# Masked multi-head attention followed by two adjacency-weighted mixing layers per graph

A Trainium2 kernel in raw Bass, and a series of changes to it. Each change is traced through the code, then its result is given.

The kernel processes 16 graphs of 512 nodes, with 48 attention slots per graph; while graph i attends, the same slots also mix graph i - 1 and prepare the first chunks of graph i + 1. PE makes scores, transposes and fp16 split products, act takes exponentials and high halves, dve does masking, statistics and low halves, pool does normalising products and residual sums, and SP issues the loads, packs and stores. Attention scores, turned probabilities and outputs have their own PSUM buffers, and all side work shares the three banks of `ps_side` in a fixed rotation. Each engine walks the same slot list in its own order, and counting semaphores such as `filled`, `emptied`, `masked` and `scored` order one engine against another. Of the phases, FIRST, SECOND, LAST and TAIL differ in which of the three kinds of work they contain, BODY contains the same kinds as SECOND, and FIRST also loads and converts the mixing weights.

## The inputs

The reference program's inputs, by name, type and shape:

~~~text
x: float32 [16, 512, 384]
adj: float32 [16, 512, 512]
L0_gnn_Wq: float32 [384, 384]
L0_gnn_bq: float32 [384]
L0_gnn_Wk: float32 [384, 384]
L0_gnn_bk: float32 [384]
L0_gnn_Wv: float32 [384, 384]
L0_gnn_bv: float32 [384]
L0_gnn_beta: float32 []
L1_gnn_Wl: float32 [2, 384, 384]
L1_gnn_bl: float32 [2, 384]
L1_gnn_Ws: float32 [2, 384, 384]
L1_gnn_bs: float32 [2, 384]
L1_gnn_Wr: float32 [2, 384, 384]
L1_gnn_br: float32 [2, 384]
L1_gnn_ln_w: float32 [2, 384]
L1_gnn_ln_b: float32 [2, 384]
~~~

## The kernel

This version passes the check below. Parts that the changes do not touch are left out, as marked.

~~~python
from contextlib import ExitStack
from math import sqrt
import concourse.bass as bass
from concourse import mybir
F32 = mybir.dt.float32
F16 = mybir.dt.float16
ALU = mybir.AluOpType
ACT = mybir.ActivationFunctionType
P = 128
B, N, D = 16, 512, 384
H = 12
HD = D // H
T = N // P
C = D // P
G = P // HD
UNITS = H * T
STEPS = UNITS // G
LAYERS = 2
PT_RING = 6
SP_RING = 3
W_SCALE = 16.0
SCORE_SCALE = 1.0 / (sqrt(HD) * W_SCALE * W_SCALE)
MASKED = -9000000000000000.0 / SCORE_SCALE
TEMPER = 1.0 / sqrt(D)
LN_EPS, CTX_EPS = 1e-5, 1e-12
BIG = 3.0e38
PACK = 16 * 3 * G
WQ, WK, WV = 0, 1, 2
BV, GAIN1, BETA1 = 0, 7, 8
SPLITS = ((0, 0), (0, 1), (1, 0))
def w_mix(layer, mat):
    return 3 + 3 * layer + mat
def b_mix(layer, mat):
    return 1 + 3 * layer + mat
PER = {"v": T, "qk": 2 * C, "h1": C, "xt": C, "gt": C, "u": LAYERS * T, "pr": LAYERS * 3 * T, "wt": LAYERS * T,
       "cx": LAYERS * T, "ot": C}
def side_work(attending, mixing, ahead, lagging=True):
    out = []
    if attending:
        out += [(0, "v", 0, 0), (1, "v", 0, 1), (3, "v", 0, 2), (5, "v", 0, 3), (6, "qk", 0, 4)]
        out += [(20, "ot", 0, 0), (36, "ot", 0, 1)]
    if lagging:
        out += [(3.5, "ot", -1, 2)]
    if mixing:
        for layer in range(LAYERS):
            s = 20 * layer
            out += [(7, "xt", -1, d) if layer == 0 else (25, "gt", -1, d) for d in range(C)]
            out += [(s + 8.5 + t, "u", -1, T * layer + t) for t in range(T)]
            out += [(s + 12 + p * 2 // 3, "pr", -1, 3 * T * layer + p) for p in range(3 * T)]
            out += [(s + 15 + t, "wt", -1, T * layer + t) for t in range(T)]
            out += [(s + 20 + t, "cx", -1, T * layer + t) for t in range(T)]
    if attending:
        out += [(8, "qk", 0, 5)]
    if ahead:
        out += [(18 + 3 * d / 4, "h1", 1, d) for d in range(C)]
        out += [(24, "qk", 1, 0), (24.5, "qk", 1, 1), (44, "qk", 1, 2), (46, "qk", 1, 3)]
    return sorted(out, key=lambda w: w[0])
def banks(work):
    table, last = {}, {}
    for r, (slot, kind, db, k) in enumerate(work):
        bank = (len(work) - 1 - r) % 3
        table[kind, db, k] = (bank, last.get(bank))
        last[bank] = (kind, db, k)
    return table, last
def build(nc, x, adj, weights, rows, cols, beta, out):
    ctx = ExitStack()
    with ctx:
        def sb(name, shape, dt=F32):
            return ctx.enter_context(nc.sbuf_tensor(name, shape, dt))
        def sem(name):
            return ctx.enter_context(nc.semaphore(name))
# ... lines 72 to 98 left out
        beta_t = sb("beta_t", [P, 2])
        ident = sb("ident", [P, P])
        tri = sb("tri", [P, 2, 2, P], F16)
        neg_max = sb("neg_max", [P, UNITS])
        z_att = sb("z_att", [P, UNITS])
        rz_att = sb("rz_att", [P, UNITS])
        u_stat = sb("u_stat", [P, 6, T])
        ln_st = sb("ln_st", [P, 4, T, 2, 6])
        ln_mv = sb("ln_mv", [P, 4, T, 2])
        ln_ve = sb("ln_ve", [P, 4, T])
        ln_rs = sb("ln_rs", [P, 4, T])
        minus_half = sb("minus_half", [P, T])
        ps_s = ctx.enter_context(nc.psum_tensor("ps_s", [P, 2, N], F32))
        ps_pt = ctx.enter_context(nc.psum_tensor("ps_pt", [P, 2, N], F32))
        ps_o = ctx.enter_context(nc.psum_tensor("ps_o", [P, N], F32))
        ps_side = ctx.enter_context(nc.psum_tensor("ps_side", [P, 3, N], F32))
# ... lines 115 to 137 left out
        adj_loaded = sem("adj_loaded")
        x2_saved = sem("x2_saved")
        stored = sem("stored")
        h1_hi = sem("h1_hi")
        qk_hi = sem("qk_hi")
        packed = [[sem(f"packed{w}{m}") for m in range(C)] for w in range(2)]
        xt_hi = sem("xt_hi")
        gt_hi = sem("gt_hi")
        gt_lo = sem("gt_lo")
        u_exp = sem("u_exp")
        u_weighted = sem("u_weighted")
        u_den = sem("u_den")
        u_inv = sem("u_inv")
        u_norm = sem("u_norm")
        u_diag = sem("u_diag")
        pr_hi = sem("pr_hi")
# ... lines 154 to 164 left out
        LN1, LN2, CTX0, CTX1 = range(4)
        NCONST = 4
        def later(i):
            return not isinstance(i, int) or i > 0
        def count(eng, value):
            return value if isinstance(value, int) else eng.to_reg(value)
        def nodes(t):
            return slice(P * t, P * t + P)
        def by_tile(dram, i):
            if isinstance(i, int):
                return dram[i].rearrange("(t p) d -> p t d", p=P)
            return dram[bass.ds(i, 1)].rearrange("o (t p) d -> p (o t) d", p=P)
        PRE, FIRST, SECOND, BODY, LAST, TAIL = "pre", "first", "second", "body", "last", "tail"
        WORK = {PRE: [(0, "h1", 1, d) for d in range(C)] + [(0, "qk", 1, k) for k in range(4)],
# ... lines 179 to 181 left out
        BEFORE = {FIRST: PRE, SECOND: FIRST, BODY: SECOND, LAST: BODY, TAIL: LAST}
        TABLE = {k: banks(w)[0] for k, w in WORK.items()}
        ENDS = {k: banks(w)[1] for k, w in WORK.items()}
        MIXING, AHEAD = (SECOND, BODY, LAST, TAIL), (FIRST, SECOND, BODY)
        def unit(i, n):
            if n >= 0:
                return (i, n) if isinstance(i, int) and i < B or not isinstance(i, int) else None
            return (i - 1, n + UNITS) if later(i) else None
        def bank_of(phase, kind, db, k):
            return TABLE[phase][kind, db, k][0]
        def pieces(phase, slot, kinds):
            return [w for w in WORK[phase] if int(w[0]) == slot and w[1] in kinds]
        STATS_SLOTS = (39, 40, 41, 43)
        MIX_WEIGHT_SLOTS = (3, 7, 11, 15, 19, 23)
        def stage_of(j):
            return j if j < 2 else 2 + j % 2
        def turn_of(j):
            return 1 if j < 2 else j // 2
        def staged(j):
            if j < 2:
                flat = pt[:, :, :].rearrange("p r n -> p (r n)")[:, j * C * D:(j + 1) * C * D]
            else:
                flat = (u_sb, adj_mix)[j % 2][:, :, :].rearrange("p t n -> p (t n)")[:, 0:C * D]
            return flat.rearrange("p (c d) -> p c d", c=C)
        block = ctx.enter_context(nc.Block())
        @block.tensor
        def _(pe):
            def take_bank(phase, i, kind, db, k):
                bank, before = TABLE[phase][kind, db, k]
                shift = 0
                if before is None and phase in BEFORE:
                    before, shift = ENDS[BEFORE[phase]].get(bank), -1
                if before is not None:
                    bk, bdb, bidx = before
                    pe.wait_ge(emptied[bk], PER[bk] * (i + bdb + shift) + bidx + 1)
                return ps_side[:, bank, :]
            def split_product(dst, left, right, chunks):
                last = None
                terms = [(c, a, b) for c in chunks for a, b in SPLITS]
                for n, (c, a, b) in enumerate(terms):
                    last = nc.tensor.matmul(dst, left(c, a), right(c, b), start=(n == 0),
                                            stop=(n == len(terms) - 1))
                return last
            def turn(dst, src, tiles):
                for j in tiles:
                    last = nc.tensor.transpose(dst[:, nodes(j)], src(j), ident[:, :])
                return last
            def piece(phase, i, kind, db, k):
# ... lines 230 to 238 left out
                elif kind == "qk":
                    pe.wait_ge(emptied["h1"], PER["h1"] * b + C)
                    last = split_product(dst, lambda c, a: w16[:, WQ + k % 2, c, a, nodes(k // 2)],
                                         lambda c, a: h1t[:, a, c, :], range(C))
                elif kind in ("h1", "xt", "gt"):
                    ln = {"h1": LN1, "xt": LN2, "gt": CTX0}[kind]
                    pe.wait_ge(ln_out[ln], T * b + T)
                    last = turn(dst, lambda j: xn[:, j, nodes(k)], range(T))
                elif kind == "u":
                    if layer == 0:
                        pe.wait_ge(emptied["xt"], PER["xt"] * b + C)
                    else:
                        pe.wait_ge(gt_hi, C * b + C)
                        pe.wait_ge(gt_lo, C * b + C)
                    last = split_product(dst, lambda c, a: ht[:, a, c, nodes(k % T)], lambda c, a: ht[:, a, c, :],
                                         range(C))
                elif kind == "pr":
                    mat, t = (k % (3 * T)) // T, k % T
                    if isinstance(b, int) and b == 0:
                        pe.wait_ge(w_lo, 9)
                    last = split_product(dst[:, 0:D], lambda c, a: ht[:, a, c, nodes(t)],
                                         lambda c, a: w16[:, w_mix(layer, mat), c, a, :], range(C))
                elif kind == "wt":
                    pe.wait_ge(u_norm, PER["u"] * b + k + 1)
                    last = turn(dst, lambda j: u_sb[:, k % T, nodes(j)], range(T))
                elif kind == "cx":
                    t = k % T
                    if t == 0:
                        pe.wait_ge(emptied["wt"], PER["wt"] * b + T * (layer + 1))
                        pe.wait_ge(wd_ready, 2 * (PER["wt"] * b + T * (layer + 1)))
                        pe.wait_ge(pr_hi, 2 * LAYERS * T * b + 2 * T * (layer + 1))
                        pe.wait_ge(pr_lo, 2 * LAYERS * T * b + 2 * T * (layer + 1))
                    terms = [(side, c) for c in range(T) for side in range(2)
# ... lines 272 to 279 left out
                else:
                    pe.wait_ge(o_t_ready, C * b + k + 1)
                    last = turn(dst, lambda j: o_t[:, nodes(j)], range(T))
                last.then_inc(filled[kind], 1)
            def side(phase, i, slot):
                for _, kind, db, k in pieces(phase, slot, PER):
                    piece(phase, i, kind, db, k)
            def scores(i, n):
                m, t, g = n // 16, n // 4 % 4, n % 4
                if n % 16 == 0:
                    for w in range(2):
                        pe.wait_ge(packed[w][m], PACK * (i + 1))
                if n >= 2 or later(i):
                    pe.wait_ge(masked, UNITS * i + n - 1)
                h = G * m + g
                nc.tensor.matmul(ps_s[:, n % 2, :], q_pack[:, h, nodes(t)], k_pack[:, h, :], start=True,
                                 stop=True).then_inc(scored, 1)
            def turn_probs(i, n):
                pe.wait_ge(exped, UNITS * i + n + 1)
                if n >= 2 or later(i):
                    pe.wait_ge(pt_ready, UNITS * i + n - 1)
                turn(ps_pt[:, n % 2, :], lambda j: sp[:, n % SP_RING, nodes(j)], range(T)).then_inc(p_turned, 1)
            def values(i, k):
                m, t = k // T, k % T
                pe.wait_ge(pt_ready, UNITS * i + G * k + G)
                if k == 0:
                    pe.wait_ge(emptied["v"], PER["v"] * i + T)
                if t == 0 and (m > 0 or later(i)):
                    pe.wait_ge(o_t_ready, C * i + m)
# ... lines 309 to 315 left out
            def iteration(phase, i):
                for n in range(UNITS):
                    if n == 2 and unit(i, n - 6):
                        values(i - 1, STEPS - 1)
                    if unit(i, n) and n + 1 < UNITS:
                        scores(i, n + 1)
                    elif phase in AHEAD:
                        scores(i + 1, 0)
                    side(phase, i, n)
                    if n % G == 2 and n > 2 and unit(i, n - 6):
                        values(i, (n - 6) // G)
                    if unit(i, n - 1):
                        turn_probs(*unit(i, n - 1))
# ... lines 329 to 339 left out
        def _(act):
            def exps(i, n):
                act.wait_ge(masked, UNITS * i + n + 1)
                nc.scalar.activation(sp[:, n % SP_RING, :], sp[:, n % SP_RING, :], ACT.Exp,
                                     bias=neg_max[:, n:n + 1], scale=-1.0,
                                     accum_out=z_att[:, n:n + 1]).then_inc(exped, 1)
            def take_probs(i, n):
                act.wait_ge(p_turned, UNITS * i + n + 1)
                if n >= PT_RING or later(i):
                    act.wait_ge(pv_done, STEPS * i + (n - PT_RING) // G + 1)
                nc.scalar.activation(pt[:, n % PT_RING, :], ps_pt[:, n % 2, :], ACT.Copy).then_inc(pt_ready, 1)
            def take_output(i, m):
                act.wait_ge(pv_done, STEPS * i + T * (m + 1))
                if m > 0 or later(i):
                    act.wait_ge(filled["ot"], C * i + m)
                nc.scalar.activation(o_t[:, :], ps_o[:, :], ACT.Copy).then_inc(o_t_ready, 1)
            def side(phase, i, slot):
                for _, kind, db, k in pieces(phase, slot, ("h1", "qk", "xt", "gt", "u", "pr", "wt")):
                    b = i + db
                    src = ps_side[:, bank_of(phase, kind, db, k), :]
                    if kind == "pr" and k % (3 * T) >= 2 * T:
                        continue
                    if kind not in ("u", "pr"):
                        act.wait_ge(filled[kind], PER[kind] * b + k + 1)
                    if kind == "h1":
                        nc.scalar.activation(h1t[:, 0, k, :], src, ACT.Relu).then_inc(h1_hi, 1)
                    elif kind == "xt":
                        nc.scalar.activation(ht[:, 0, k, :], src, ACT.Relu).then_inc(xt_hi, 1)
                    elif kind == "qk":
                        w, m = k % 2, k // 2
                        if m > 0:
                            act.wait_ge(packed[w][m - 1], PACK * (b + 1))
                        elif later(b):
                            act.wait_ge(packed[w][C - 1], PACK * b)
                        nc.scalar.activation(qk_split[:, w, 0, :], src, ACT.Identity,
                                             bias=col16[:, w, m:m + 1]).then_inc(qk_hi, 1)
                    elif kind == "gt":
                        if k > 1 or later(b):
                            act.wait_ge(gt_lo, C * b + max(k - 1, 0))
                            act.wait_ge(gt_hi, C * b + max(k - 1, 0))
                        nc.scalar.activation(hr[:, k % 2, :], src, ACT.Relu, bias=col_t[:, 3, k:k + 1],
                                             scale=col_t[:, 2, k:k + 1]).then_inc(emptied["gt"], 1)
                    elif kind == "u":
                        t = k % T
                        act.wait_ge(emptied["u"], PER["u"] * b + k + 1)
                        nc.scalar.activation(u_sb[:, t, :], u_sb[:, t, :], ACT.Exp, bias=u_stat[:, 0, t:t + 1],
                                             scale=-1.0, accum_out=u_stat[:, 1, t:t + 1]).then_inc(u_exp, 1)
                    elif kind == "pr":
                        mat, t = (k % (3 * T)) // T, k % T
                        act.wait_ge(emptied["pr"], PER["pr"] * b + k + 1)
                        nc.scalar.activation(h16[:, mat, 0, t, :], hf[:, k % 2, :], ACT.Copy).then_inc(pr_hi, 1)
                    else:
                        t = k % T
                        nc.scalar.activation(wt[:, 0, :, nodes(t)], src.rearrange("p (c q) -> p c q", c=T),
                                             ACT.Copy).then_inc(wt_hi, 1)
            def weight_hi(j):
                act.wait_ge(w_loaded[stage_of(j)], 16 * turn_of(j))
                nc.scalar.activation(w16[:, j, :, 0, :], staged(j), ACT.Copy, scale=W_SCALE).then_inc(w_hi, 1)
            def iteration(phase, i):
                for n in range(UNITS):
                    if unit(i, n):
                        exps(i, n)
                    if unit(i, n - 2):
                        take_probs(*unit(i, n - 2))
                    if n == 2 and unit(i, n - 6):
                        take_output(i - 1, C - 1)
                    if n in (19, 35) and unit(i, n):
                        take_output(i, n // 16 - 1)
                    if phase == FIRST and n in MIX_WEIGHT_SLOTS:
                        weight_hi(3 + MIX_WEIGHT_SLOTS.index(n))
                    side(phase, i, n)
            act.wait_ge(consts, NCONST)
            for j in range(3):
                weight_hi(j)
            act.wait_ge(w_lo, 2)
            side(PRE, -1, 0)
            iteration(FIRST, 0)
# ... lines 417 to 422 left out
        def _(dve):
            def mask_scores(i, n):
                t = n // 4 % 4
                if n < G * T and n % G == 0:
                    dve.wait_ge(mask_ready, T * i + t + 1)
                if n >= SP_RING or later(i):
                    dve.wait_ge(p_turned, UNITS * i + n - SP_RING + 1)
                due = count(dve, UNITS * i + n + 1)
                dve.wait_ge(consts, NCONST)
                dve.wait_ge(scored, due)
                nc.vector.tensor_tensor_reduce(sp[:, n % SP_RING, :], ps_s[:, n % 2, :], maskb[:, t, :],
                                               -SCORE_SCALE, BIG, ALU.add, ALU.min,
                                               neg_max[:, n:n + 1]).then_inc(masked, 1)
            def make_mask(b, t):
                dve.wait_ge(mask_loaded[t], 16 * (b + 1))
                if t > 0 or later(b):
                    dve.wait_ge(mask_ready, T * b + t)
                nc.vector.tensor_scalar(mask_t[:, :], maskb[:, t, :], 0.0, MASKED, ALU.is_le,
                                        ALU.mult).then_inc(mask_half, 1)
                dve.wait_ge(mask_half, T * b + t + 1)
                nc.vector.scalar_tensor_tensor(out=maskb[:, t, :], in0=maskb[:, t, :], scalar=beta_t[:, 1:2],
                                               in1=mask_t[:, :], op0=ALU.mult, op1=ALU.add).then_inc(mask_ready, 1)
            def normalise_output(i, m):
                n0 = 16 * m
                dve.wait_ge(exped, UNITS * i + n0 + 16)
                nc.vector.reciprocal(rz_att[:, n0:n0 + 16], z_att[:, n0:n0 + 16]).then_inc(rz_ready, 1)
            def stats(ln, src, t, part=0):
                nc.vector.bn_stats(ln_st[:, ln, t, part, :], src).then_inc(ln_stat[ln], 1)
            def aggregate(ln, b):
                parts = 2 if ln == LN2 else 1
                due = count(dve, parts * (T * b + T))
                dve.wait_ge(consts, NCONST)
                dve.wait_ge(ln_stat[ln], due)
                for t in range(T):
                    nc.vector.bn_aggr(ln_mv[:, ln, t, :],
                                      ln_st[:, ln, t, 0:parts, :].rearrange("p a s -> p (a s)")).then_inc(ln_aggr[ln], 1)
            def normalise(ln, b, src):
                dve.wait_ge(ln_inv[ln], b + 1)
                for t in range(T):
                    nc.vector.tensor_scalar(xn[:, t, :], src[:, t, :], ln_mv[:, ln, t, 0:1], ln_rs[:, ln, t:t + 1],
                                            ALU.subtract, ALU.mult).then_inc(ln_out[ln], 1)
            def side(phase, i, slot):
                for _, kind, db, k in pieces(phase, slot, PER):
# ... lines 466 to 468 left out
                    if kind == "v":
# ... lines 470 to 474 left out
                        nc.vector.scalar_tensor_tensor(out=v_nat[:, k, :], in0=src[:, 0:D], scalar=1.0 / W_SCALE,
                                                       in1=row_t[:, BV, :], op0=ALU.mult,
                                                       op1=ALU.add).then_inc(emptied["v"], 1)
                    elif kind == "qk":
                        w, m = k % 2, k // 2
                        dve.wait_ge(qk_hi, PER["qk"] * b + k + 1)
                        nc.vector.scalar_tensor_tensor(out=qk_split[:, w, 1, :], in0=src, scalar=col16[:, w, m:m + 1],
                                                       in1=qk_split[:, w, 0, :], op0=ALU.add,
                                                       op1=ALU.subtract).then_inc(emptied["qk"], 1)
                    elif kind in ("h1", "xt"):
                        dst, hi = (h1t, h1_hi) if kind == "h1" else (ht, xt_hi)
                        dve.wait_ge(hi, C * b + k + 1)
                        nc.vector.scalar_tensor_tensor(out=dst[:, 1, k, :], in0=src, scalar=0.0, in1=dst[:, 0, k, :],
                                                       op0=ALU.max, op1=ALU.subtract).then_inc(emptied[kind], 1)
                    elif kind == "gt":
                        dve.wait_ge(emptied["gt"], C * b + k + 1)
                        nc.vector.tensor_copy(ht[:, 0, k, :], hr[:, k % 2, :]).then_inc(gt_hi, 1)
                        if k % 2 == 0:
                            dve.wait_ge(gt_hi, C * b + k + 1)
                            nc.vector.tensor_tensor(ht[:, 1, k, :], hr[:, k % 2, :], ht[:, 0, k, :],
                                                    ALU.subtract).then_inc(gt_lo, 1)
                    elif kind == "u":
                        t = k % T
                        dve.wait_ge(filled["u"], PER["u"] * b + k + 1)
                        nc.vector.tensor_scalar(u_sb[:, t, :], src, -TEMPER, BIG, ALU.mult, ALU.min,
                                                accum_out=u_stat[:, 0, t:t + 1]).then_inc(emptied["u"], 1)
                    elif kind == "pr":
                        mat, t = (k % (3 * T)) // T, k % T
                        if mat < 2:
                            q0 = 2 * T * layer
                            if q0 + mat * T + t >= 2 or later(b):
                                dve.wait_ge(pr_lo, 2 * T * LAYERS * b + q0 + mat * T + t - 1)
                        dve.wait_ge(filled["pr"], PER["pr"] * b + k + 1)
                        dst = hf[:, k % 2, :] if mat < 2 else hs[:, t, :]
                        nc.vector.scalar_tensor_tensor(out=dst, in0=src[:, 0:D], scalar=1.0 / W_SCALE,
                                                       in1=row_t[:, b_mix(layer, mat), :], op0=ALU.mult,
                                                       op1=ALU.add).then_inc(emptied["pr"], 1)
                    elif kind == "wt":
                        t = k % T
                        dve.wait_ge(wt_hi, PER["wt"] * b + k + 1)
                        nc.vector.tensor_tensor(wt[:, 1, :, nodes(t)], src.rearrange("p (c q) -> p c q", c=T),
                                                wt[:, 0, :, nodes(t)], ALU.subtract).then_inc(emptied["wt"], 1)
# ... lines 517 to 527 left out
                    else:
                        dve.wait_ge(rz_ready, C * b + k + 1)
                        if k > 0 or later(b):
                            dve.wait_ge(x_res_ready, C * b + k)
                        dve.wait_ge(filled["ot"], PER["ot"] * b + k + 1)
                        nc.vector.tensor_tensor(o_n[:, :, :].rearrange("p t (g e) -> p (t g) e", g=G),
                                                src.rearrange("p (a e) -> p a e", e=HD),
                                                rz_att[:, 16 * k:16 * k + 16].unsqueeze(2).to_broadcast([P, 16, HD]),
                                                ALU.mult).then_inc(emptied["ot"], 1)
            def between(phase, i, slot):
                mixing, ahead, b = phase in MIXING, phase in AHEAD, i - 1
                if mixing:
                    if slot == 5:
                        dve.wait_ge(x_res_ready, C * b + C)
                        for t in range(T):
                            stats(LN2, x_res[:, t, D - P:D], t, 1)
                    if slot == 5.5:
                        aggregate(LN2, b)
                    if slot == 6:
                        if later(b):
                            dve.wait_ge(fin, T * b)
                        normalise(LN2, b, x_res)
                    for layer in range(LAYERS):
                        s = slot - 20 * layer
                        k0 = PER["u"] * b + T * layer
                        if s in range(9, 9 + T):
                            t = s - 9
                            if layer == 0 and t == 0:
                                dve.wait_ge(adj_loaded, 16 * (b + 1))
                            dve.wait_ge(u_exp, k0 + t + 1)
                            nc.vector.tensor_tensor_reduce(u_sb[:, t, :], u_sb[:, t, :], adj_mix[:, t, :], 1.0, 0.0,
                                                           ALU.mult, ALU.add,
                                                           u_stat[:, 2, t:t + 1]).then_inc(u_weighted, 1)
                        if s == 13:
                            dve.wait_ge(u_weighted, k0 + T)
                            nc.vector.scalar_tensor_tensor(out=u_stat[:, 3, :], in0=u_stat[:, 1, :], scalar=1e-10,
                                                           in1=u_stat[:, 2, :], op0=ALU.mult,
                                                           op1=ALU.add).then_inc(u_den, 1)
                            dve.wait_ge(u_den, LAYERS * b + layer + 1)
                            nc.vector.reciprocal(u_stat[:, 4, :], u_stat[:, 3, :]).then_inc(u_inv, 1)
                        if s == 16:
                            for t in range(T):
                                dve.wait_ge(u_norm, k0 + t + 1)
                                nc.vector.tensor_tensor_reduce(mask_t[:, nodes(t)], u_sb[:, t, nodes(t)], ident[:, :], 1.0, 0.0,
                                                               ALU.mult, ALU.add,
                                                               u_stat[:, 5, t:t + 1]).then_inc(u_diag, 1)
                    if slot == 23.5:
                        aggregate(CTX0, b)
# ... lines 576 to 583 left out
                        if t == 0:
                            dve.wait_ge(x2_saved, 16 * (b + 1))
                        dve.wait_ge(fin_pre, T * b + t + 1)
                        nc.vector.scalar_tensor_tensor(out=x2[:, t, :], in0=xn[:, t, :], scalar=0.0,
                                                       in1=x2[:, t, :], op0=ALU.max,
                                                       op1=ALU.add).then_inc(fin, 1)
                if phase != TAIL and slot in STATS_SLOTS:
                    if slot == STATS_SLOTS[0]:
                        dve.wait_ge(x_res_ready, C * i + C - 1)
                    t = STATS_SLOTS.index(slot)
                    stats(LN2, x_res[:, t, 0:D - P], t)
                if phase != TAIL and slot == 8:
                    make_mask(i, T - 1)
                if slot % 16 == 2 and unit(i, slot - 6):
                    before, first = unit(i, slot - 6)
                    normalise_output(before, first // 16)
                if ahead:
# ... lines 601 to 610 left out
            def weight_lo(j):
                dve.wait_ge(w_hi, j + 1)
                nc.vector.scalar_tensor_tensor(out=w16[:, j, :, 1, :], in0=staged(j), scalar=W_SCALE,
                                               in1=w16[:, j, :, 0, :], op0=ALU.mult,
                                               op1=ALU.subtract).then_inc(w_lo, 1)
            def iteration(phase, i):
                for n in range(UNITS):
                    if unit(i, n) and n + 1 < UNITS:
                        mask_scores(i, n + 1)
                    elif phase in AHEAD:
                        mask_scores(i + 1, 0)
                    if phase == FIRST and n in MIX_WEIGHT_SLOTS:
                        weight_lo(3 + MIX_WEIGHT_SLOTS.index(n))
                    between(phase, i, n)
                    side(phase, i, n)
                    between(phase, i, n + 0.5)
# ... lines 627 to 648 left out
        def _(pool):
            def inverse_root(ln, b):
                due = count(pool, T * b + T)
                pool.wait_ge(consts, NCONST)
                pool.wait_ge(ln_aggr[ln], due)
                nc.gpsimd.tensor_scalar(ln_ve[:, ln, :], ln_mv[:, ln, :, 1], LN_EPS if ln in (LN1, LN2) else CTX_EPS,
                                        1.0, ALU.add, ALU.mult).then_inc(ln_eps[ln], 1)
                pool.wait_ge(ln_eps[ln], b + 1)
                nc.gpsimd.tensor_tensor(ln_rs[:, ln, :], ln_ve[:, ln, :], minus_half[:, :],
                                        ALU.pow).then_inc(ln_inv[ln], 1)
            def side(phase, i, slot):
                for _, kind, db, k in pieces(phase, slot, ("gt", "pr", "wt", "ot")):
                    b = i + db
                    if kind == "gt":
                        if k % 2 == 0:
                            continue
                        pool.wait_ge(gt_hi, C * b + k + 1)
                        nc.gpsimd.tensor_tensor(ht[:, 1, k, :], hr[:, k % 2, :], ht[:, 0, k, :],
                                                ALU.subtract).then_inc(gt_lo, 1)
                    elif kind == "pr":
                        layer, mat, t = k // (3 * T), (k % (3 * T)) // T, k % T
                        if mat == 2:
                            continue
                        pool.wait_ge(pr_hi, 2 * T * LAYERS * b + 2 * T * layer + T * mat + t + 1)
                        nc.gpsimd.tensor_tensor(h16[:, mat, 1, t, :], hf[:, k % 2, :], h16[:, mat, 0, t, :],
                                                ALU.subtract).then_inc(pr_lo, 1)
                    elif kind == "wt":
                        t = k % T
                        pool.wait_ge(emptied["wt"], PER["wt"] * b + k + 1)
                        for above in range(2):
                            nc.gpsimd.tensor_tensor(wd[:, above, :, t, :], wt[:, :, t, nodes(t)], tri[:, above, :, :],
                                                    ALU.mult).then_inc(wd_ready, 1)
                    else:
                        if k == 0:
                            pool.wait_ge(xr_loaded, 16 * (b + 1))
                        pool.wait_ge(emptied["ot"], C * b + k + 1)
                        nc.gpsimd.tensor_tensor(x_res[:, :, nodes(k)], x_res[:, :, nodes(k)], o_n[:, :, :],
                                                ALU.add).then_inc(x_res_ready, 1)
            def between(phase, i, slot):
                mixing, ahead, b = phase in MIXING, phase in AHEAD, i - 1
                if mixing:
                    for at, ln in ((5, LN2), (23, CTX0), (43, CTX1)):
                        if slot == at:
                            inverse_root(ln, b)
                    for layer in range(LAYERS):
                        if slot == 13 + 20 * layer:
                            due = count(pool, LAYERS * b + layer + 1)
                            pool.wait_ge(consts, NCONST)
                            pool.wait_ge(u_inv, due)
                            for t in range(T):
                                nc.gpsimd.tensor_scalar(u_sb[:, t, :], u_sb[:, t, :], u_stat[:, 4, t:t + 1], 1.0,
                                                        ALU.mult, ALU.mult).then_inc(u_norm, 1)
                    if slot == 44:
                        for t in range(T):
                            pool.wait_ge(ln_out[CTX1], T * b + t + 1)
                            nc.gpsimd.tensor_tensor(xn[:, t, :], xn[:, t, :], row_t[:, GAIN1, :],
                                                    ALU.mult).then_inc(fin_gain, 1)
                            pool.wait_ge(fin_gain, T * b + t + 1)
                            nc.gpsimd.tensor_tensor(xn[:, t, :], xn[:, t, :], row_t[:, BETA1, :],
                                                    ALU.add).then_inc(fin_pre, 1)
                if ahead:
                    if slot == 15:
                        inverse_root(LN1, i + 1)
            def iteration(phase, i):
                for n in range(UNITS):
                    side(phase, i, n)
                    between(phase, i, n)
            nc.gpsimd.memset(ident[:, :], 0.0).then_inc(w_made, 1)
            nc.gpsimd.memset(tri[:, :, :, :], 1.0).then_inc(w_made, 1)
            nc.gpsimd.memset(minus_half[:, :], -0.5).then_inc(w_made, 1)
            pool.wait_ge(w_made, 3)
            nc.gpsimd.affine_select(out=ident[:, :], in_=ident[:, :], compare_op=ALU.not_equal, fill=1.0, base=0,
                                    pattern=[[-1, P]], channel_multiplier=1).then_inc(w_made, 1)
            nc.gpsimd.affine_select(out=tri[:, 0, :, :], in_=tri[:, 0, :, :], compare_op=ALU.is_gt, fill=0.0, base=0,
                                    pattern=[[0, 2], [-1, P]], channel_multiplier=1).then_inc(consts, 1)
            nc.gpsimd.affine_select(out=tri[:, 1, :, :], in_=tri[:, 1, :, :], compare_op=ALU.is_gt, fill=0.0, base=0,
                                    pattern=[[0, 2], [1, P]], channel_multiplier=-1).then_inc(consts, 1)
            pool.wait_ge(w_made, 4)
            inverse_root(LN1, 0)
            iteration(FIRST, 0)
            iteration(SECOND, 1)
            with pool.Fori(2, B - 1) as i:
                iteration(BODY, i)
            iteration(LAST, B - 1)
            iteration(TAIL, B)
        @block.sync
        def _(sp_q):
            def pack(b, k):
                w, m = k % 2, k // 2
                due = count(sp_q, PER["qk"] * b + k + 1)
                sp_q.wait_ge(consts, NCONST)
                sp_q.wait_ge(emptied["qk"], due)
                if later(b):
                    due = count(sp_q, UNITS * (b - 1) + 16 * (m + 1))
                    sp_q.wait_ge(consts, NCONST)
                    sp_q.wait_ge(scored, due)
                dst = q_pack if w == 0 else k_pack
                order = (0, 0, 1) if w == 0 else (0, 1, 0)
                for r, half in enumerate(order):
                    for g in range(G):
                        sp_q.dma_start(dst[HD * r:HD * r + HD, G * m + g, :],
                                       qk_split[HD * g:HD * g + HD, w, half, :]).then_inc(packed[w][m], 16)
            def load_mask(b, t):
                src = by_tile(adj, b)[:, t, :]
                if later(b):
                    due = count(sp_q, UNITS * (b - 1) + 16 * (C - 1) + G * (t + 1))
                    sp_q.wait_ge(consts, NCONST)
                    sp_q.wait_ge(masked, due)
                sp_q.dma_start(maskb[:, t, :], src).then_inc(mask_loaded[t], 16)
            def iteration(phase, i):
                mixing, ahead, b = phase in MIXING, phase in AHEAD, i - 1
                for slot in range(UNITS):
# ... lines 761 to 782 left out
                    if ahead and slot == 7:
# ... lines 784 to 788 left out
                        else:
                            due = count(sp_q, C * (i + 1))
                            sp_q.wait_ge(consts, NCONST)
                            sp_q.wait_ge(filled["h1"], due)
                        sp_q.dma_start(xn[:, :, :], src).then_inc(x1_loaded, 16)
                    if phase != TAIL and slot == 34:
                        src = by_tile(adj, i)
                        if mixing:
                            due = count(sp_q, PER["u"] * b + PER["u"])
                            sp_q.wait_ge(consts, NCONST)
                            sp_q.wait_ge(u_weighted, due)
                        else:
                            sp_q.wait_ge(w_lo, 8)
                        sp_q.dma_start(adj_mix[:, :, :], src).then_inc(adj_loaded, 16)
                    if ahead and slot in (35, 39, 43):
                        load_mask(i + 1, (slot - 35) // 4)
                    if phase == FIRST and slot in MIX_WEIGHT_SLOTS:
                        load_weight(3 + MIX_WEIGHT_SLOTS.index(slot))
                    if phase != TAIL and slot == 9:
                        for k in (4, 5):
                            pack(i, k)
                    for _, kind, db, k in pieces(phase, slot, ("qk",)):
                        if db == 1:
                            pack(i + 1, k)
                    if mixing and slot == UNITS - 1:
                        dst = by_tile(out, b)
                        due = count(sp_q, T * b + T)
                        sp_q.wait_ge(consts, NCONST)
                        sp_q.wait_ge(fin, due)
                        sp_q.dma_start(dst, x2[:, :, :]).then_inc(stored, 16)
            def load_weight(j):
                if j >= 4:
                    sp_q.wait_ge(w_lo, j - 1)
                sp_q.dma_start(staged(j), weights[j].rearrange("(c p) n -> p c n", p=P)).then_inc(
                    w_loaded[stage_of(j)], 16)
            sp_q.dma_start(xn[:, :, :], by_tile(x, 0)).then_inc(x1_loaded, 16)
            sp_q.dma_start(col_t[:, :, :], cols).then_inc(const_dma, 16)
            sp_q.dma_start(beta_t[:, 0:1], beta).then_inc(const_dma, 16)
            for j in range(3):
                load_weight(j)
            for t in range(T - 1):
                load_mask(0, t)
            sp_q.dma_start(row_t[:, :, :], rows).then_inc(rows_loaded, 16)
            for k in range(4):
                pack(0, k)
            iteration(FIRST, 0)
            iteration(SECOND, 1)
            with sp_q.Fori(2, B - 1) as i:
                iteration(BODY, i)
            iteration(LAST, B - 1)
            iteration(TAIL, B)
            sp_q.wait_ge(stored, 16 * B)
def kernel(**inputs):
# ... lines 842 to 862 left out
    args = {k: nc.dram_tensor(f"in_{k}", v.shape, _mybir.dt.from_np(v.dtype), kind="ExternalInput").ap()
            for k, v in arrays.items()}
    out = nc.dram_tensor("out_0", (B, N, D), _mybir.dt.float32, kind="ExternalOutput").ap()
# ... lines 866 to 869 left out
~~~

## The check

Each version is built for the chip and then run in the instruction-level simulator with its race detector on. The run must end, and the outputs must be finite and agree with the reference within bounds. A version can fail by a data race (a PSUM bank conflict among them), a semaphore race, a deadlock, NaN or inf, wrong values, a read of memory that it has not written, or a refusal by the build. The simulator fills memory that was never written with NaN and refuses most reads of bytes that still belong to an earlier tile.

## Change 1, to the kernel above

~~~diff
--- before.py
+++ after.py
@@ -541,17 +541,17 @@
                         dve.wait_ge(x_res_ready, C * b + C)
                         for t in range(T):
                             stats(LN2, x_res[:, t, D - P:D], t, 1)
-                    if slot == 5.5:
+                    if slot == 4.5:
                         aggregate(LN2, b)
-                    if slot == 6:
+                    if slot == 5:
                         if later(b):
                             dve.wait_ge(fin, T * b)
                         normalise(LN2, b, x_res)
                     for layer in range(LAYERS):
                         s = slot - 20 * layer
                         k0 = PER["u"] * b + T * layer
-                        if s in range(9, 9 + T):
-                            t = s - 9
+                        if s in range(8, 8 + T):
+                            t = s - 8
                             if layer == 0 and t == 0:
                                 dve.wait_ge(adj_loaded, 16 * (b + 1))
                             dve.wait_ge(u_exp, k0 + t + 1)
~~~

The change moves dve's LN2 aggregate, its LN2 normalise and the adjacency weighting of u_sb to earlier slots. Two things are to be checked: whether every ln_stat[LN2] increment that aggregate waits for is issued ahead of that wait on dve, and whether each u_exp count the weighting waits for can be reached from emptied["u"] increments that dve has already issued.

On dve, `iteration` calls `between(phase, i, n)`, `side(phase, i, n)`, then `between(phase, i, n + 0.5)`. For LN2, `aggregate` has `parts` equal to 2 and waits for `parts * (T * b + T)`, which is 8 in SECOND, where b = 0. Iteration 0 supplies four increments through STATS_SLOTS. The other four are the part 1 calls of slot 5, and the wait now stands at 4.5, ahead of them. The Trainium skill's page "PSUM — Partial Sum Buffer" states that VectorE's queue is strict FIFO, so dve holds at 4 of 8. `ln_aggr[LN2]` stays below 4, which stops pool's `inverse_root` in slot 5, and act's `exps(1, 6)` lacks `masked` 55 from dve's slot 5.

The u pieces sit at `s + 8.5 + t`, so dve empties tile 0 in `side` of slot 8. Its weighting now runs in `between` of slot 8, before that `side`. It awaits `u_exp` k0 + 1, while act's exponential awaits `emptied["u"]` k0 + 1. This second circle lies behind the stop at 4.5, which is met first.

Verdict: it deadlocks.

Result: the version deadlocked.

~~~text
DeadlockException: Deadlock detected!
simulate(): machine quiescent with 16 timeline(s) still parked — deadlock:
  core 0 I-10351: parked on SemWait { wait: SyncWait { sync_type: semaphore, id: 188, ant_name: Some("ln_out1"), wait_mode: sem_ge_imm, wait_value: Some(4), wait_reg: None }, receive_overhead_ns: 0 }
  core 0 I-5854: parked on DeviceAcquire { device: Engine { engine: Activation, component: WAIT_STAGE }, role: OTHER, parts: DeviceParts { mask: 65535, mode: 0 } }
  core 0 I-5854: parked on SemWait { wait: SyncWait { sync_type: semaphore, id: 131, ant_name: Some("masked"), wait_mode: sem_ge_imm, wait_value: Some(55), wait_reg: None }, receive_overhead_ns: 8 }
  core 0 I-5856: parked on DeviceAcquire { device: Engine { engine: Activation, component: WAIT_STAGE }, role: OTHER, parts: DeviceParts { mask: 65535, mode: 0 } }
[cut]
~~~

## Change 2, to the kernel above

~~~diff
--- before.py
+++ after.py
@@ -141,6 +141,7 @@
         h1_hi = sem("h1_hi")
         qk_hi = sem("qk_hi")
         packed = [[sem(f"packed{w}{m}") for m in range(C)] for w in range(2)]
+        first_keys = [sem(f"first_keys{m}") for m in range(2)]
         xt_hi = sem("xt_hi")
         gt_hi = sem("gt_hi")
         gt_lo = sem("gt_lo")
@@ -168,6 +169,10 @@
             return not isinstance(i, int) or i > 0
         def count(eng, value):
             return value if isinstance(value, int) else eng.to_reg(value)
+        def packing(w, m, b):
+            if w == 1 and m < 2:
+                return (packed[w][m], PACK * b) if later(b) else (first_keys[m], PACK)
+            return packed[w][m], PACK * (b + 1)
         def nodes(t):
             return slice(P * t, P * t + P)
         def by_tile(dram, i):
@@ -288,7 +293,8 @@
                 m, t, g = n // 16, n // 4 % 4, n % 4
                 if n % 16 == 0:
                     for w in range(2):
-                        pe.wait_ge(packed[w][m], PACK * (i + 1))
+                        done, due = packing(w, m, i)
+                        pe.wait_ge(done, due)
                 if n >= 2 or later(i):
                     pe.wait_ge(masked, UNITS * i + n - 1)
                 h = G * m + g
@@ -368,7 +374,8 @@
                     elif kind == "qk":
                         w, m = k % 2, k // 2
                         if m > 0:
-                            act.wait_ge(packed[w][m - 1], PACK * (b + 1))
+                            done, due = packing(w, m - 1, b)
+                            act.wait_ge(done, due)
                         elif later(b):
                             act.wait_ge(packed[w][C - 1], PACK * b)
                         nc.scalar.activation(qk_split[:, w, 0, :], src, ACT.Identity,
@@ -725,6 +732,12 @@
                                     pattern=[[0, 2], [1, P]], channel_multiplier=-1).then_inc(consts, 1)
             pool.wait_ge(w_made, 4)
             inverse_root(LN1, 0)
+            for m in range(2):
+                pool.wait_ge(emptied["qk"], 2 * m + 2)
+                for r, half in enumerate((0, 1, 0)):
+                    for g in range(G):
+                        nc.gpsimd.dma_start(k_pack[HD * r:HD * r + HD, G * m + g, :],
+                                            qk_split[HD * g:HD * g + HD, 1, half, :]).then_inc(first_keys[m], 16)
             iteration(FIRST, 0)
             iteration(SECOND, 1)
             with pool.Fori(2, B - 1) as i:
@@ -802,8 +815,8 @@
                         sp_q.dma_start(adj_mix[:, :, :], src).then_inc(adj_loaded, 16)
                     if ahead and slot in (35, 39, 43):
                         load_mask(i + 1, (slot - 35) // 4)
-                    if phase == FIRST and slot in MIX_WEIGHT_SLOTS:
-                        load_weight(3 + MIX_WEIGHT_SLOTS.index(slot))
+                    if phase == FIRST and slot in MIX_WEIGHT_SLOTS[:-2]:
+                        load_weight(5 + MIX_WEIGHT_SLOTS.index(slot))
                     if phase != TAIL and slot == 9:
                         for k in (4, 5):
                             pack(i, k)
@@ -824,13 +837,17 @@
             sp_q.dma_start(xn[:, :, :], by_tile(x, 0)).then_inc(x1_loaded, 16)
             sp_q.dma_start(col_t[:, :, :], cols).then_inc(const_dma, 16)
             sp_q.dma_start(beta_t[:, 0:1], beta).then_inc(const_dma, 16)
-            for j in range(3):
-                load_weight(j)
-            for t in range(T - 1):
-                load_mask(0, t)
+            load_weight(0)
+            load_weight(1)
+            load_mask(0, 0)
+            load_weight(2)
+            load_mask(0, 1)
+            load_mask(0, 2)
             sp_q.dma_start(row_t[:, :, :], rows).then_inc(rows_loaded, 16)
-            for k in range(4):
-                pack(0, k)
+            load_weight(3)
+            pack(0, 0)
+            load_weight(4)
+            pack(0, 2)
             iteration(FIRST, 0)
             iteration(SECOND, 1)
             with sp_q.Fori(2, B - 1) as i:
~~~

The change sends graph 0's first two k_pack chunks through gpsimd DMAs counted on first_keys, and issues weight loads 3 to 8 earlier, loads 3 and 4 ahead of `iteration(FIRST, 0)`. Two things are to be checked: whether packing names, for every graph and chunk, the semaphore and count that its DMAs reach, and whether load_weight(4), ahead of pack(0, 2), can get its w_lo count and overwrites only staged data already consumed.

For each m, pool issues 3 × G = 12 DMAs of 16 counts, so `first_keys[m]` reaches 192 = `PACK`, as `packing(1, m, 0)` returns. Graph 0 adds nothing to `packed[1][m]` for m < 2, and each later graph adds 192 there, so graph b completes at `PACK * b`. Queries and chunk 2 keep graph 0's SP transfers and `PACK * (b + 1)`. Pool's wait for 2m + 2 follows the emptying of k = 2m + 1, and act rewrites that `qk_split` half for k = 3 and 5 only after `first_keys[0]` and `first_keys[1]`.

`load_weight(4)` writes `u_sb`, which held weight 2, after `w_lo` 3. `weight_lo(2)` waited for `w_hi` 3, so both readers of weight 2 are done. The first three conversions need loads 0 to 2, ahead on SP, and act's calls ahead of `side(PRE, -1, 0)`. In PRE, k = 2 needs `pack(0, 0)`, also ahead, and k = 3 needs pool. The delayed `pack(0, 2)` first serves act's k = 4 in slot 6, after `weight_lo(3)` in slot 3. `load_weight(3)` fills `adj_mix` for its first turn.

Verdict: it passes the check.

Result: the version passed the check.

## Change 3, on top of change 2

~~~diff
--- before.py
+++ after.py
@@ -293,8 +293,7 @@
                 m, t, g = n // 16, n // 4 % 4, n % 4
                 if n % 16 == 0:
                     for w in range(2):
-                        done, due = packing(w, m, i)
-                        pe.wait_ge(done, due)
+                        pe.wait_ge(packed[w][m], PACK * (i + 1))
                 if n >= 2 or later(i):
                     pe.wait_ge(masked, UNITS * i + n - 1)
                 h = G * m + g
~~~

The change makes scores wait on packed[w][m] at PACK * (i + 1) instead of on the pair returned by packing. Two things are to be checked: whether packed[1][0] and packed[1][1] can reach that count before the scores that wait for it must run, and whether the wait covers every DMA into the k_pack chunk that the matmul reads, graph 0's included.

In the version it starts from, SP packs graph 0 with k = 0, 2, 4 and 5, while key chunks 0 and 1 go through pool onto `first_keys`. The first `pack` that adds to `packed[1][0]` is `pack(1, 1)`, in slot 24 of FIRST. `scores(0, 0)` now waits on that semaphore for `PACK * (i + 1)` = 192 with the count at 0. PE holds, so `scored` stays 0 and dve cannot get past `mask_scores` to slot 3, where `weight_lo(3)` would bring `w_lo` to 4. SP reaches `load_weight(5)` in slot 3, which waits for `w_lo` 4, so it never arrives at slot 24; `pack(1, 1)` would also require `scored` 16. The circle PE, SP, dve, PE is closed, and act's first `exps` lacks `masked` 1.

For coverage, graph 0's twelve transfers into each of key chunks 0 and 1 increment `first_keys[m]`, which `scores` no longer names. The wait therefore counts none of them. The wait stands before the matmul on PE, so PE parks ahead of it.

Verdict: it deadlocks.

Result: the version deadlocked.

~~~text
DeadlockException: Deadlock detected!
simulate(): machine quiescent with 25 timeline(s) still parked — deadlock:
  core 0 I-10227: parked on SemWait { wait: SyncWait { sync_type: semaphore, id: 129, ant_name: Some("w_lo"), wait_mode: sem_ge_imm, wait_value: Some(4), wait_reg: None }, receive_overhead_ns: 0 }
  core 0 I-10829: parked on DeviceAcquire { device: Engine { engine: DVE, component: WAIT_STAGE }, role: OTHER, parts: DeviceParts { mask: 65535, mode: 0 } }
  core 0 I-115: parked on DeviceAcquire { device: Engine { engine: PE, component: WAIT_STAGE }, role: OTHER, parts: DeviceParts { mask: 65535, mode: 0 } }
  core 0 I-115: parked on SemWait { wait: SyncWait { sync_type: semaphore, id: 155, ant_name: Some("packed10"), wait_mode: sem_ge_imm, wait_value: Some(192), wait_reg: None }, receive_overhead_ns: 29 }
[cut]
~~~
